# A change to a kernel

A Trainium2 kernel in raw Bass. Each change is traced through the code before it is run; then its result is given, and at the end why.

## The inputs

From the reference program:

~~~python
kernel_name = 'mk_gnn_resnorm_d1_gnn_r32_179265'
_drawn_inputs = setup_inputs
def setup_inputs(seed: int=0):
    np.random.seed(seed)
    _w = jnp.asarray
    def _rec_inputs():
        import jax
        import jax.numpy as jnp
        _gk = jax.random.key(seed)
        x = -0.0003713 + 1 * jax.random.normal(jax.random.fold_in(_gk, 1), (3125, 128), jnp.float32)
        src = jax.random.randint(jax.random.fold_in(_gk, 2), (50000,), 0, 3125, jnp.int32)
        dst = jax.random.randint(jax.random.fold_in(_gk, 3), (50000,), 0, 3125, jnp.int32)
        _o = jnp.argsort(dst, stable=True)
        src = src[_o]
        dst = dst[_o]
        return (x, src, dst)
    x, src, dst = _rec_inputs()
    def _L0_gnn_setup():
        import jax, jax.numpy as jnp
        import numpy as np
        N_NODES = 3125
        N_EDGES = 18750
        H = 128
        NUM_STEPS = 5
        key = jax.random.key(seed)
        ks = jax.random.split(key, 8)
        s = 0.05
        return {'x': jax.random.normal(ks[0], (N_NODES, H), dtype=jnp.float32), 'edge_index': jax.random.randint(ks[1], (2, N_EDGES), 0, N_NODES, dtype=jnp.int64), 'W_msg': jax.random.normal(ks[2], (H, H), dtype=jnp.float32) * s, 'b_msg': jax.random.normal(ks[3], (H,), dtype=jnp.float32) * s, 'W_ih': jax.random.normal(ks[4], (3 * H, H), dtype=jnp.float32) * s, 'W_hh': jax.random.normal(ks[5], (3 * H, H), dtype=jnp.float32) * s, 'b_ih': jax.random.normal(ks[6], (3 * H,), dtype=jnp.float32) * s, 'b_hh': jax.random.normal(ks[7], (3 * H,), dtype=jnp.float32) * s}
    _L0_gnn_all = _L0_gnn_setup()
    _L0_gnn_in = {k: v for k, v in _L0_gnn_all.items() if k in ('W_msg', 'b_msg', 'W_ih', 'W_hh', 'b_ih', 'b_hh')}
    del _L0_gnn_all
    return {'x': x, 'src': src, 'dst': dst, 'L0_gnn_W_msg': _L0_gnn_in['W_msg'], 'L0_gnn_b_msg': _L0_gnn_in['b_msg'], 'L0_gnn_W_ih': _L0_gnn_in['W_ih'], 'L0_gnn_W_hh': _L0_gnn_in['W_hh'], 'L0_gnn_b_ih': _L0_gnn_in['b_ih'], 'L0_gnn_b_hh': _L0_gnn_in['b_hh']}
def setup_inputs(seed=0):
    import zlib
    import numpy as np
    out = dict(_drawn_inputs(seed))
    spreads = {}
    factors = {}
    for name, (base, spread) in spreads.items():
        noise = np.random.default_rng([zlib.crc32(name.encode()), seed]).standard_normal(out[name].shape)
        drawn = base * np.exp(spread * noise) if base else spread * noise
        out[name] = jnp.asarray(drawn.astype(out[name].dtype))
    for name, factor in factors.items():
        out[name] = (out[name] * factor).astype(out[name].dtype)
    return out
~~~

## The kernel

This version passes the check below. Parts that the changes do not touch are left out, as marked.

~~~python
from contextlib import ExitStack
import concourse.bass as bass
from concourse import mybir
ALU = mybir.AluOpType
ACT = mybir.ActivationFunctionType
F32 = mybir.dt.float32
F32R = mybir.dt.float32r
F16 = mybir.dt.float16
BF16 = mybir.dt.bfloat16
I32 = mybir.dt.int32
U16 = mybir.dt.uint16
P = 128
H = 128
STEPS = 5
EPS = 1e-5
ROUND = 1.5 * 2.0 ** 23
GROUP = 16
RANGES = P // GROUP
WIN = 384
CHUNKS = WIN // P
REPEAT = 128
BANKS = 8
BANK = 512
PAIR = 2
LAG = 2
COUNT_BANKS = (6, 7)
RING = 3
SLOTS = 4
LINE = 32
R_BANK, Z_BANK, IN_BANK, HN_BANK = 0, 1, 2, 7
AGG_BANKS = (4, 5)
MSG_BANKS = (3, 6)
REST_BANKS = (6, 7)
def gnn_kernel(nc, x, src, dst, w_msg, b_msg, w_ih, w_hh, b_ih, b_hh, out):
    N = x.shape[0]
    E = src.shape[0]
    KT = -(-N // P)
    GT = P // GROUP
    TAIL = N - (KT - 1) * P
    GLAST = -(-TAIL // GROUP)
    KLAST = GLAST * GROUP
    NG = (KT - 1) * GT + GLAST
    SETS = 2
    GS = NG // SETS
    RB = NG * GROUP // RANGES
    HB = RB // 2
    NP = RANGES * RB
    WORDS = NP // 2
    DR = 125
    DW = E // DR
    UNITS = -(-KT // 2)
    BLOCKS = WORDS // BANK
    REST = WORDS - BLOCKS * BANK
    assert GS * SETS == NG and NP == NG * GROUP and NP >= N and DR * DW == E and REST > 0
    assert (KT - 1) % 2 == 0 and 2 * BLOCKS == COUNT_BANKS[0] and 2 * KLAST == P and WIN > 2 * REPEAT
    with ExitStack() as ctx:
        def sb(name, shape, dt):
            return ctx.enter_context(nc.sbuf_tensor(name, shape, dt))
        def sem(name):
            return ctx.enter_context(nc.semaphore(name))
        def lines(size):
            return -(-size // LINE) * LINE
        TILE = WORDS * 4
        AT_PARTS = KT * TILE
        AT_S = AT_PARTS + KT * 2 * H * 4
        STAGE = 2 * GT * HB * 4
        ARENA = lines(nc.sbuf_base)
        def at(name, shape, dt, offset):
            return nc.alloc_sbuf_tensor_at(name, shape, dt, offset=ARENA + offset)
        top = [AT_S]
        def following(name, shape, dt):
            size = 2 if dt in (F16, BF16, U16) else 4
            for n in shape[1:]:
                size *= n
            tensor = at(name, shape, dt, top[0])
            top[0] += lines(size)
            return tensor
        A = at("A", [P, KT, WORDS], F32R, 0)
# ... lines 79 to 81 left out
        parts = at("parts", [P, KT, 2, H], F32R, AT_PARTS)
        parts_f32 = parts[:, :, :, :].rearrange("p k t h -> p (k t h)").bitcast(F32).rearrange(
            "p (k t h) -> p k t h", k=KT, t=2)
# ... lines 85 to 97 left out
        first = at("first", [P, 2, WORDS], F32, AT_S)
        spread_last = at("spread_last", [P, BLOCKS, BANK], F32R, AT_S + WORDS * 4)
        spread_next = at("spread_next", [P, BLOCKS, BANK], F32R, AT_S + STAGE)
        spread_rest = at("spread_rest", [P, KT, REST], F32R, AT_S + STAGE + lines(BLOCKS * BANK * 4))
        msg32_first = at("msg32_first", [P, 2, 2, H], F32, AT_S)
        ring = at("ring", [P, SLOTS, 2, RB], F32R, AT_S)
        where = [AT_S + lines(SLOTS * 2 * RB * 4)]
        def work(name, n):
            tensor = at(name, [P, n], F32, where[0])
            where[0] += lines(n * 4)
            return tensor[:, :]
        gate_r, pre_n, cand, diff = (work(n, RB) for n in ("gate_r", "pre_n", "cand", "diff"))
# ... lines 110 to 112 left out
        assert where[0] <= top[0]
        x_nodes = at("x_nodes", [P, KT, H], F32, 0)
        w_raw = at("w_raw", [P, 7, P], F32, KT * H * 4)
        edge_at = [lines(KT * H * 4 + 7 * P * 4)]
        def prep(name, n, dt):
            tensor = at(name, [P, n], dt, edge_at[0])
            edge_at[0] += lines(n * 4)
            return tensor[:, :]
        dst_rows = prep("dst_rows", DW, I32)
        below = prep("below", NG, F32)
        thr_row = prep("thr_row", NG, F32)
        row_of = prep("row_of", SETS * DW, I32).rearrange("p (s w) -> p s w", s=SETS)
        win_dst = prep("win_dst", SETS * WIN, I32).rearrange("p (s w) -> p s w", s=SETS)
        win_src = prep("win_src", SETS * WIN, I32).rearrange("p (s w) -> p s w", s=SETS)
        key = prep("key", SETS * WIN, F32).rearrange("p (s w) -> p s w", s=SETS)
        valid = prep("valid", SETS * WIN, F32).rearrange("p (s w) -> p s w", s=SETS)
        rng = prep("rng", SETS * WIN, F32).rearrange("p (s w) -> p s w", s=SETS)
        rowin = prep("rowin", SETS * WIN, F32).rearrange("p (s w) -> p s w", s=SETS)
        place_c, place_q = prep("place_c", WIN, I32), prep("place_q", WIN, I32)
        def gen(name, n, dt=F32):
            return prep(name, n, dt)
        g_msg = gen("g_msg", KT * H).rearrange("p (k h) -> p k h", k=KT)
        g_agg, g_iota, g_hot = gen("g_agg", NP), gen("g_iota", NP), gen("g_hot", NP)
        g_src, g_c, g_q = gen("g_src", DW, I32), gen("g_c", DW, I32), gen("g_q", DW, I32)
        g_row, g_last, g_edge, g_zero = gen("g_row", DW), gen("g_last", DW), gen("g_edge", H), gen("g_zero", P)
        g_index, g_idle = gen("g_index", 1, I32), gen("g_idle", 2)
        assert edge_at[0] <= (KT - 2) * TILE
        final = at("final", [P, KT, WORDS], F32, 0)
        y = final[:, :, 0:H]
        res = final[:, :, H:2 * H]
        stats = final[:, :, 2 * H:2 * H + 6]
        mv = final[:, :, 2 * H + 8:2 * H + 10]
        std = final[:, :, 2 * H + 10:2 * H + 11]
        rstd = final[:, :, 2 * H + 12:2 * H + 13]
        assert 2 * H + 13 <= RB
        arena = sb("arena", [P, (top[0] + ARENA - nc.sbuf_base + LINE) // 4], F32)
        hT = sb("hT", [P, NP], F32)
        ident = sb("ident", [P, P], F32)
        wT = sb("wT", [P, 7, P], F32)
        bmsg = sb("bmsg", [P, H], F32)
        small = sb("small", [P, 32], F32)
        assert arena is not None
        PS = ctx.enter_context(nc.psum_tensor("PS", [P, BANKS, BANK], F32))
        bih = small[:, 0:3]
# ... lines 157 to 161 left out
        before = small[0:GS, 13:15]
# ... lines 163 to 169 left out
        flag = small[0:1, 27:28].bitcast(I32)
        h_pairs = hT[:, :].rearrange("p (i f s j) -> p i f s j", i=RANGES // 2, f=2, s=2)
        def half(b):
            return h_pairs[:, b // 2, :, b % 2, :]
        def folded(flat):
            return flat.rearrange("p (f j) -> p f j", f=2)
        def words(b):
            return b // 2 * RB, b // 2 * RB + RB
        dst_in, x_in, w_in, b_in = (sem(n) for n in ("dst_in", "x_in", "w_in", "b_in"))
# ... lines 179 to 181 left out
        starts_set, windows_in = sem("starts_set"), [sem("windows_in0"), sem("windows_in1")]
        keys_made, keys_turned, slots_kept, matched_made, matched_summed, flag_set = (
            sem(n) for n in ("keys_made", "keys_turned", "slots_kept", "matched_made", "matched_summed", "flag_set"))
# ... lines 185 to 190 left out
        h_ready, msg_made, msg32_ready, high_ready, parts_ready = (
            sem(n) for n in ("h_ready", "msg_made", "msg32_ready", "high_ready", "parts_ready"))
# ... lines 193 to 206 left out
        messages = nc.dram_tensor("messages", (N, H), F32, kind="Internal").ap()
        MU = -(-KT // 4)
        def by_place(nodes, tiles):
            whole = nodes[0:(KT - 1) * P, :].rearrange("(k q c) h -> q c k h", q=GT, c=GROUP)
            pairs = [(whole[q], tiles[q:P:GT, 0:KT - 1, :]) for q in range(GT)]
            for q in range(-(-TAIL // GROUP)):
                n = min(GROUP, TAIL - q * GROUP)
                first_node = (KT - 1) * P + q * GROUP
                pairs.append((nodes[first_node:first_node + n, :], tiles[q:q + GLAST * (n - 1) + 1:GLAST, KT - 1, :]))
            return pairs
        dst_2d = dst.rearrange("(a b) -> a b", b=DW)
        src_2d = src.rearrange("(a b) -> a b", b=DW)
        MOVES = GT + -(-TAIL // GROUP)
        def width(u):
            return min(2, KT - 2 * u)
        def groups(k):
            return GT if k < KT - 1 else GLAST
        def stores(k):
            return 16 * RANGES * (k // 2 + (2 if k == KT - 1 else 1))
        def updates_for(positions):
            return 2 * -(-positions // (2 * RB))
        def unit_needs(u):
            return updates_for(min(2 * P * (u + 1), NP))
        IN_FIRST = {3: (0, 1), 4: (2,), 5: (3, 4), 6: (5,), 7: (6, 7)}
        IN_LAST = range(9)
        AT_TILE = {P // 8 - 4: (9, 10), P // 8 - 2: (11,), P // 8: (12,)}
        def late_units(t):
            return range(8 if t == 1 else 9, UNITS)
        PIECES = UNITS
        def piece(t, b, e):
            return ((t - 1) * (RANGES // 2) + b // 2) * PIECES + e
        def piece_done(t, b, e):
            return ring_made, piece(t, b, e) + 1
        def slot_free(t, b, e):
            order, e_before = divmod(piece(t, b, e) - SLOTS, PIECES)
            if e_before == PIECES - 1:
                return agg_made, 2 * order + 2
            return ring_used, order * (PIECES - 1) + e_before + 1
        def piece_out(t, b, e):
            return ring[:, piece(t, b, e) % SLOTS, 0:width(e), :]
        def piece_in(b, e):
            lo, hi = words(b)
            return A_low[:, 2 * e:2 * e + width(e), lo:hi]
        QUADS = -(-KT // 4)
        EARLY_QUADS = 3
        IN_RANGE = {3: (0,), 5: (1, 2), 7: (3,)}
        def quad(g):
            return range(4 * g, min(4 * g + 4, KT)), (KLAST if 4 * g == KT - 1 else P)
        def msg32(t, u):
            buffer = msg32_first[:, :, :, :] if t == 0 else msg32_later
            return buffer[:, (t * UNITS + u) % 2, :, :]
        def msg_bank(t, u):
            return MSG_BANKS[(t * UNITS + u) % 2]
        block = ctx.enter_context(nc.Block())
        @block.sync
        def _(sp):
            sp.dma_start(dst_rows[0:DR, :], dst_2d).then_inc(dst_in, 16)
            sp.wait_ge(tail_zeroed, 1)
            for nodes, places in by_place(x, x_nodes):
                sp.dma_start(places, nodes).then_inc(x_in, 16)
            sp.wait_ge(flag_set, 1)
            fast = sp.value_load(flag, min_val=0, max_val=1)
            with sp.If(fast == 1):
# ... lines 270 to 298 left out
            for q in range(GT):
                sp.dma_start(whole[q], res[q:P:GT, 0:early, :]).then_inc(out_stored, 16)
            for k in range(early, KT - 1):
                sp.wait_ge(res_made, k + 1)
                sp.dma_start(out[k * P:(k + 1) * P, :].rearrange("(q c) h -> c q h", q=GT, c=GROUP),
                             res[:, k, :]).then_inc(out_stored, 16)
            sp.wait_ge(out_stored, 16 * (GT + KT - 1 - early))
        @block.gpsimd
        def _(pool):
            nc.gpsimd.memset(x_nodes[:, KT - 1, :], 0.0).then_inc(tail_zeroed, 1)
            nc.gpsimd.iota(thr_row[0:DR, :], pattern=[[GROUP, NG]], base=0, channel_multiplier=0,
                           allow_small_or_imprecise_dtypes=True)
            nc.gpsimd.iota(thr_part, pattern=[[GROUP * GS, SETS]], base=0, channel_multiplier=GROUP,
                           allow_small_or_imprecise_dtypes=True)
            nc.gpsimd.memset(ones, 1.0).then_inc(consts_made, 1)
            nc.gpsimd.memset(ident[:, :], 0.0).then_inc(zeroed, 1)
            pool.wait_ge(zeroed, 1)
            nc.gpsimd.affine_select(out=ident[:, :], in_=ident[:, :], compare_op=ALU.not_equal, fill=1.0,
                                    base=0, pattern=[[-1, P]], channel_multiplier=1).then_inc(consts_made, 1)
            nc.gpsimd.iota(iota_row, pattern=[[1, RB]], base=0, channel_multiplier=0,
                           allow_small_or_imprecise_dtypes=True)
            nc.gpsimd.iota(iota_key.rearrange("p m c -> p (m c)"), pattern=[[1, P], [0, PAIR * CHUNKS]], base=1,
                           channel_multiplier=0, allow_small_or_imprecise_dtypes=True)
            nc.gpsimd.memset(eps, EPS).then_inc(consts_made, 1)
            pool.wait_ge(rows_set, 1)
            for s in range(SETS):
                nc.gpsimd.indirect_dma_start(
                    out=row_of[0:GS, s, :], out_offset=None, in_=dst_2d,
                    in_offset=bass.IndirectOffsetOnAxis(ap=row_i[:, s:s + 1], axis=0)).then_inc(rows_in, 16)
            pool.wait_ge(starts_set, 1)
            for s in range(SETS):
                for data, to in ((dst_2d, win_dst), (src_2d, win_src)):
                    nc.gpsimd.indirect_dma_start(
                        out=to[0:GS, s, :], out_offset=None, in_=data,
                        in_offset=bass.IndirectOffsetOnAxis(ap=start_i[:, s:s + 1], axis=1)).then_inc(windows_in[s], 16)
            pool.wait_ge(flag_set, 1)
            fast = pool.value_load(flag, min_val=0, max_val=1)
            with pool.If(fast == 1):
                pool.wait_ge(n_made, RANGES)
                for t in range(1, STEPS):
                    for b in range(1, RANGES, 2):
                        for e in range(PIECES):
                            if t == STEPS - 1 and b == 3 and e == SLOTS:
                                pool.wait_ge(agg_made, (STEPS - 2) * RANGES + 2)
                                nc.gpsimd.memset(y[:, KT - 1, :], 0.0).then_inc(y_zeroed, 1)
                            if piece(t, b, e) >= SLOTS:
                                pool.wait_ge(*slot_free(t, b, e))
                            nc.gpsimd.tensor_copy(piece_out(t, b, e), piece_in(b, e)).then_inc(ring_made, 1)
            with pool.Else():
                nc.gpsimd.iota(g_iota, pattern=[[1, NP]], base=0, channel_multiplier=0,
                               allow_small_or_imprecise_dtypes=True)
                nc.gpsimd.memset(g_zero, 0.0).then_inc(gs_consts, 1)
                def hold_wait(n):
                    pool.wait_ge(gs_idle, n)
                    nc.gpsimd.tensor_tensor(g_idle[:, 1:2], g_idle[:, 0:1], g_idle[:, 0:1], ALU.add).then_inc(gs_idle, 1)
                nc.gpsimd.memset(g_idle[:, 0:1], 0.0).then_inc(gs_idle, 1)
                with pool.Fori(0, STEPS) as t:
                    pool.wait_ge(gs_msg_stored, t * (16 * MOVES) + (16 * MOVES + 16))
                    hold_wait(t * (DW + 1) + 1)
                    with pool.Fori(0, DW) as e:
                        pool.wait_ge(gs_index, t * DW + (e + 1))
                        hold_wait(t * (DW + 1) + (e + 2))
                        nc.gpsimd.indirect_dma_start(
                            out=g_edge[0:DR, :], out_offset=None, in_=messages,
                            in_offset=bass.IndirectOffsetOnAxis(ap=g_index[0:DR, :], axis=0)).then_inc(gs_edges_in, 16)
                pool.wait_ge(gs_edges_in, 16 * DW * STEPS)
                pool.wait_ge(gs_gates_made, STEPS * RANGES)
                nc.gpsimd.memset(y[:, KT - 1, :], 0.0).then_inc(y_zeroed, 1)
            pool.wait_ge(res_made, KT)
            for nodes, places in by_place(out, res)[GT:]:
                pool.dma_start(nodes, places).then_inc(tail_stored, 16)
            pool.wait_ge(tail_stored, 16 * (MOVES - GT))
        @block.tensor
        def _(pe):
            def message(t, u):
                n_before = t * UNITS + u
                if t > 0:
                    pe.wait_ge(h_ready, (t - 1) * RANGES + unit_needs(u))
                if n_before >= 2:
                    pe.wait_ge(msg32_ready, n_before - 1)
                for k in range(2 * u, 2 * u + width(u)):
                    for side in range(2 if k == KT - 1 else 1):
                        n = KLAST if k == KT - 1 else P
                        mm = pe.matmul(PS[side * n:(side + 1) * n, msg_bank(t, u), k % 2 * H:(k % 2 + 1) * H],
                                       hT[:, k * P:k * P + n], wT[:, 6, :], start=True, stop=True)
                mm.then_inc(msg_made, 1)
            def turn_back(g):
                tiles, n = quad(g)
                if g >= 2:
                    pe.wait_ge(y_made, g - 1)
                for k in tiles:
                    mm = pe.transpose(PS[0:n, MSG_BANKS[g % 2], (k % 4) * P:(k % 4 + 1) * P],
                                      hT[:, k * P:k * P + n], ident[:, :])
                mm.then_inc(out_turned, 1)
            pe.wait_ge(consts_made, 1)
            pe.wait_ge(below_made, 1)
            for s in range(SETS):
                mm = pe.matmul(PS[0:GS, 0, s:s + 1], below[0:DR, s * GS:(s + 1) * GS], ones[0:DR, :],
                               start=True, stop=True)
            mm.then_inc(rows_counted, 1)
            pe.wait_ge(consts_made, 3)
            pe.wait_ge(w_in, 48)
            for g in range(7):
                mm = pe.transpose(PS[:, 6 + g // 4, (g % 4) * P:(g % 4 + 1) * P], w_raw[:, g, :], ident[:, :])
            mm.then_inc(w_turned, 1)
            pe.wait_ge(x_in, 16 * MOVES)
            for k in range(KT):
                b = k // 4
                if k % 4 == 0 and b >= 2:
                    pe.wait_ge(x_kept, b - 1)
                n = KLAST if k == KT - 1 else P
                mm = pe.transpose(PS[:, 4 + b % 2, (k % 4) * P:(k % 4) * P + n], x_nodes[0:n, k, :], ident[0:n, 0:n])
                if k % 4 == 3 or k == KT - 1:
                    mm.then_inc(x_turned, 1)
            pe.wait_ge(w_kept, 1)
            pe.wait_ge(x_kept, -(-KT // 4))
            for u in range(len(MSG_BANKS)):
                message(0, u)
            for s in range(SETS):
                pe.wait_ge(keys_made, s + 1)
                for a, t in enumerate((key, rowin)):
                    for c in range(CHUNKS):
                        mm = pe.transpose(PS[:, (0, 1, 4, 5)[2 * s + a], c * GS:(c + 1) * GS],
                                          t[0:GS, s, c * P:(c + 1) * P], ident[0:GS, 0:GS])
                mm.then_inc(keys_turned, 1)
            pe.wait_ge(matched_made, 1)
            for s in range(SETS):
                mm = pe.matmul(PS[0:1, 7, 0:1], matched[:, s:s + 1], ones[0:GS, :], start=(s == 0), stop=(s == 1))
            mm.then_inc(matched_summed, 1)
            for u in range(len(MSG_BANKS), UNITS):
                message(0, u)
            pe.wait_ge(flag_set, 1)
            fast = pe.value_load(flag, min_val=0, max_val=1)
            with pe.If(fast == 1):
                def count(g):
                    pe.wait_ge(hots_ready, g + 1)
                    if g >= 2:
                        pe.wait_ge(count_kept, g - 1)
                    for c in range(CHUNKS):
                        mm = pe.matmul(PS[:, COUNT_BANKS[g % 2], 0:RB], hot_key[:, g // PAIR % 2, :, g % PAIR * CHUNKS + c],
                                       hot_row[:, g % RING, c, :], start=(c == 0), stop=(c == CHUNKS - 1))
                    mm.then_inc(counted, 1)
                def both_parts(k, bank, n, moving, start=False, stop=False):
                    last = 1 if k == KT - 1 else 2
                    for part in range(last):
                        mm = pe.matmul(PS[:, bank, 0:n], parts[:, k, part, :], moving,
                                       start=start and part == 0, stop=stop and part == last - 1, skip_group_check=True)
                    return mm
                def upper(k, j, stop=False):
                    return both_parts(k, j, BANK, A[:, k, j * BANK:(j + 1) * BANK], start=k == 0, stop=stop)
                def lower(k, j, buffer, stop=False):
                    return both_parts(k, BLOCKS + j, BANK, buffer[:, j, :], start=k == 0, stop=stop)
                def lower_now(k, j):
                    pe.wait_ge(spread_made, k * BLOCKS + j + 1)
                    lower(k, j, spread).then_inc(spread_used, 1)
                pe.wait_ge(parts_ready, UNITS)
                for k in range(KT):
                    for q in range(groups(k)):
# ... lines 457 to 484 left out
                for j in range(BLOCKS):
                    upper(KT - 1, j, stop=True).then_inc(first_made, 1)
                both_parts(KT - 1, REST_BANKS[0], REST, A[:, KT - 1, BLOCKS * BANK:WORDS], stop=True).then_inc(first_made, 1)
                pe.wait_ge(rest_made, 2)
                both_parts(KT - 1, REST_BANKS[1], REST, spread_rest[:, KT - 1, :], stop=True).then_inc(first_made, 1)
                for j in range(BLOCKS):
                    pe.wait_ge(last_made, j + 1)
                    lower(KT - 1, j, spread_last, stop=True).then_inc(first_made, 1)
                def gates(t, b, units=()):
                    done = t * RANGES + b
# ... lines 495 to 519 left out
                    pe.matmul(PS[:, HN_BANK, 0:RB], wT[:, 5, :], hb, start=True, stop=True)
                    pe.matmul(PS[:, IN_BANK, 0:RB], wT[:, 2, :], gb, start=True, stop=True).then_inc(n_made, 1)
                for b in range(RANGES):
                    gates(0, b, IN_FIRST.get(b, ()))
# ... lines 524 to 536 left out
                def step(t):
                    last = t == STEPS - 1
                    for b in range(RANGES):
# ... lines 540 to 542 left out
                        for k in range(KT):
                            if b == 0:
# ... lines 545 to 548 left out
                                if k % 2 == 0:
                                    pe.wait_ge(parts_ready, t * UNITS + k // 2 + 1)
                            if b > 0 and k == KT // 2:
                                gates(t, b - 1)
# ... lines 553 to 567 left out
            with pe.Else():
                pe.wait_ge(gs_consts, 1)
                pe.wait_ge(h_ready, RANGES)
                with pe.Fori(0, STEPS) as t:
# ... lines 572 to 594 left out
                    for b in range(RANGES):
# ... lines 596 to 600 left out
                        pe.matmul(PS[:, 4, 0:RB], wT[:, 5, :], hb, start=True, stop=True)
                        pe.matmul(PS[:, 5, 0:RB], wT[:, 2, :], gb, start=True, stop=True).then_inc(gs_gates_made, 1)
                pe.wait_ge(h_ready, STEPS * RANGES + RANGES)
                for g in range(QUADS):
                    turn_back(g)
        @block.scalar
        def _(act):
# ... lines 608 to 610 left out
            act.dma_start(bmsg[:, :], bass.AP(tensor=b_msg.tensor, offset=b_msg.offset,
                                              ap=[[0, P], [1, H]])).then_inc(b_in, 16)
            with nc.allow_non_contiguous_dma(reason="biases to partitions, 384 numbers each"):
                act.dma_start(bih, b_ih.rearrange("(g p) -> p g", p=P)).then_inc(b_in, 16)
                act.dma_start(bhh, b_hh.rearrange("(g p) -> p g", p=P)).then_inc(b_in, 16)
            act.wait_ge(w_turned, 1)
            nc.scalar.activation(wT[:, 0:4, :], PS[:, 6, :].rearrange("p (g h) -> p g h", g=4), ACT.Copy)
            nc.scalar.activation(wT[:, 4:7, :], PS[:, 7, 0:3 * P].rearrange("p (g h) -> p g h", g=3),
                                 ACT.Copy).then_inc(w_kept, 1)
            for b in range(-(-KT // 4)):
                n = min(4 * P, NP - 4 * b * P)
                act.wait_ge(x_turned, b + 1)
                nc.scalar.activation(hT[:, 4 * b * P:4 * b * P + n], PS[:, 4 + b % 2, 0:n],
                                     ACT.Copy).then_inc(x_kept, 1)
            def high_part(t, u):
                w = width(u)
                act.wait_ge(msg32_ready, t * UNITS + u + 1)
                if w == 2:
                    nc.scalar.activation(parts[:, 2 * u:2 * u + 2, 0, :], msg32(t, u), ACT.Copy).then_inc(high_ready, 1)
                else:
                    nc.scalar.activation(parts[0:KLAST, KT - 1, 0, :], msg32(t, u)[0:KLAST, 0, :], ACT.Copy)
                    nc.scalar.activation(parts[KLAST:P, KT - 1, 1, :], msg32(t, u)[KLAST:P, 0, :],
                                         ACT.Copy).then_inc(high_ready, 1)
            def deviation(first_quad, past):
                for g in range(first_quad, past):
                    tiles, n = quad(g)
                    a, z = tiles[0], tiles[-1] + 1
                    act.wait_ge(mv_made, z)
                    last = nc.scalar.activation(std[0:n, a:z, 0], mv[0:n, a:z, 1], ACT.Sqrt, bias=eps[0:n, :])
                    last.then_inc(std_made, 1)
            def keep_slots(s):
                act.wait_ge(keys_turned, s + 1)
                nc.scalar.activation(
                    keyT[:, s * GS * CHUNKS:(s + 1) * GS * CHUNKS].rearrange("p (g c) -> p c g", c=CHUNKS),
                    PS[:, (0, 4)[s], 0:CHUNKS * GS].rearrange("p (c g) -> p c g", c=CHUNKS),
                    ACT.Copy).then_inc(slots_kept, 1)
                nc.scalar.activation(
                    rowT[s][:, :].rearrange("p (g c) -> p c g", c=CHUNKS),
                    PS[:, (1, 5)[s], 0:CHUNKS * GS].rearrange("p (c g) -> p c g", c=CHUNKS),
                    ACT.Copy).then_inc(slots_kept, 1)
            keep_slots(0)
            keep_slots(1)
            for u in range(UNITS):
                high_part(0, u)
            act.wait_ge(consts_made, 3)
            act.wait_ge(flag_set, 1)
            fast = act.value_load(flag, min_val=0, max_val=1)
            with act.If(fast == 1):
                def keep_count(k, q):
                    g = k * GT + q
                    act.wait_ge(counted, g + 1)
                    nc.scalar.activation(stage_high[:, k % 2, q, :], PS[:, COUNT_BANKS[g % 2], 0:HB], ACT.Copy)
                    nc.scalar.activation(stage_low[:, k % 2, q, :], PS[:, COUNT_BANKS[g % 2], HB:RB],
                                         ACT.Copy).then_inc(count_kept, 1)
                def spread_block(k, j):
                    if k:
                        act.wait_ge(spread_used, (k - 1) * BLOCKS + j + 1)
                    nc.scalar.activation(spread[:, j, :], A_low[:, k, j * BANK:(j + 1) * BANK],
                                         ACT.Copy).then_inc(spread_made, 1)
                for k in range(KT):
                    if k >= LAG:
# ... lines 672 to 678 left out
                for j in range(BLOCKS):
                    nc.scalar.activation(spread_last[:, j, :], A_low[:, KT - 1, j * BANK:(j + 1) * BANK],
                                         ACT.Copy).then_inc(last_made, 1)
                for which, j, ready in ((0, 0, 1), (0, 2, 3), (1, 0, 6), (1, 2, 8)):
                    act.wait_ge(first_made, ready)
                    nc.scalar.activation(first[:, which, j * BANK:(j + 1) * BANK], PS[:, which * BLOCKS + j, :],
                                         ACT.Copy).then_inc(kept_by_act, 1)
                def keep_agg(t, b):
                    done = (t - 1) * RANGES + b
                    act.wait_ge(agg_made, done + 1)
                    act.wait_ge(n_made, done + RANGES - 1)
                    nc.scalar.activation(agg[b % 2], PS[:, AGG_BANKS[b % 2], 0:RB], ACT.Copy).then_inc(agg_kept, 1)
                def sigmoids(t, b):
                    done = t * RANGES + b
                    act.wait_ge(rz_made, done + 1)
                    if done:
                        act.wait_ge(n_half, done)
                    nc.scalar.activation(gate_r, PS[:, R_BANK, 0:RB], ACT.Sigmoid, bias=brz[:, 0:1])
                    if done >= 2:
                        act.wait_ge(zd_made, done - 1)
                    nc.scalar.activation(gate_z[b % 2], PS[:, Z_BANK, 0:RB], ACT.Sigmoid, bias=brz[:, 1:2]).then_inc(rz_ready, 1)
                def candidate(t, b):
                    done = t * RANGES + b
                    act.wait_ge(pre_ready, done + 1)
                    if done:
                        act.wait_ge(h_ready, done)
                    nc.scalar.activation(cand, pre_n, ACT.Tanh, bias=bih[:, 2:3]).then_inc(cand_ready, 1)
# ... lines 706 to 736 left out
            with act.Else():
                act.sem_inc(h_ready, RANGES)
                with act.Fori(0, STEPS) as t:
                    act.wait_ge(gs_summed, t + 1)
                    last = nc.scalar.activation(g_agg.rearrange("p (r c) -> p r c", r=RANGES), PS[:, :, 0:RB], ACT.Copy)
                    last.then_inc(gs_agg_kept, 1)
                    for b in range(RANGES):
# ... lines 744 to 750 left out
        def _(dve):
            order = [0]
            def link(ins):
                order[0] += 1
                ins.then_inc(prep_chain, 1)
                dve.wait_ge(prep_chain, order[0])
            dve.wait_ge(dst_in, 16)
            link(nc.vector.tensor_copy(first_dst, dst_rows[0:DR, 0:1]))
            def message(t, u):
                w = width(u)
                n_before = t * UNITS + u
                dve.wait_ge(msg_made, n_before + 1)
                if n_before >= 2:
                    dve.wait_ge(parts_ready, n_before - 1)
                nc.vector.tensor_tensor(msg32(t, u)[:, 0:w, :],
                                        PS[:, msg_bank(t, u), 0:w * H].rearrange("p (k h) -> p k h", k=w),
                                        bmsg[:, :].unsqueeze(1).to_broadcast([P, w, H]),
                                        ALU.add).then_inc(msg32_ready, 1)
            def low_part(t, u):
                dve.wait_ge(high_ready, t * UNITS + u + 1)
                if width(u) == 2:
                    nc.vector.tensor_tensor(parts[:, 2 * u:2 * u + 2, 1, :], msg32(t, u),
                                            parts_f32[:, 2 * u:2 * u + 2, 0, :], ALU.subtract).then_inc(parts_ready, 1)
                else:
                    nc.vector.tensor_tensor(parts[KLAST:P, KT - 1, 0, :], msg32(t, u)[KLAST:P, 0, :],
                                            parts_f32[KLAST:P, KT - 1, 1, :], ALU.subtract).then_inc(parts_ready, 1)
            def both(t, units):
                for u in units:
                    if u == units[0]:
                        message(t, u)
                    if u < units[-1]:
                        message(t, u + 1)
                    low_part(t, u)
            def statistics(g):
                tiles, n = quad(g)
# ... lines 786 to 788 left out
                nc.vector.tensor_tensor(y[0:n, a:z, :], y[0:n, a:z, :],
                                        PS[0:n, MSG_BANKS[g % 2], 0:(z - a) * P].rearrange("p (k h) -> p k h", h=P),
                                        ALU.add).then_inc(y_made, 1)
                dve.wait_ge(y_made, g + 1)
# ... lines 793 to 798 left out
            def norm(first_quad, past):
                for g in range(first_quad, past):
                    tiles, n = quad(g)
                    a, z = tiles[0], tiles[-1] + 1
                    dve.wait_ge(std_made, g + 1)
                    nc.vector.reciprocal(rstd[0:n, a:z, 0], std[0:n, a:z, 0]).then_inc(rstd_made, 1)
                dve.wait_ge(rstd_made, past)
                for g in range(first_quad, past):
                    tiles, n = quad(g)
                    for k in tiles:
                        nc.vector.tensor_scalar(res[0:n, k, :], y[0:n, k, :], mv[0:n, k, 0:1], rstd[0:n, k, 0:1],
                                                ALU.subtract, ALU.mult).then_inc(res_made, 1)
            dve.wait_ge(consts_made, 1)
            nc.vector.tensor_scalar(below[0:DR, :], thr_row[0:DR, :], first_dst, None, ALU.is_gt).then_inc(below_made, 1)
            dve.wait_ge(rows_counted, 1)
            link(nc.vector.tensor_scalar(row_f, PS[0:GS, 0, 0:SETS], -1.0, 0.0, ALU.add, ALU.max))
            nc.vector.tensor_copy(row_i, row_f).then_inc(rows_set, 1)
            dve.wait_ge(b_in, 48)
            nc.vector.tensor_tensor(brz, bih[:, 0:2], bhh[:, 0:2], ALU.add)
            dve.wait_ge(rows_in, 32)
# ... lines 819 to 823 left out
            link(nc.vector.scalar_tensor_tensor(out=start_f, in0=row_f, scalar=float(DW), in1=before,
                                                op0=ALU.mult, op1=ALU.add))
            nc.vector.tensor_scalar(start_i, start_f, float(E - WIN), None, ALU.min).then_inc(starts_set, 1)
            for s in range(SETS):
                v2 = rng[0:GS, s, :]
                d, r, k, v, a, w = (t[0:GS, s, :] for t in (win_dst, win_src, key, valid, rng, rowin))
                r2, r3 = place_c[0:GS, :], place_q[0:GS, :]
                dve.wait_ge(windows_in[s], 32)
                link(nc.vector.tensor_scalar(k, d, thr_part[:, s:s + 1], None, ALU.subtract))
                link(nc.vector.tensor_scalar(v, k, 0.0, None, ALU.is_ge))
                link(nc.vector.scalar_tensor_tensor(out=v, in0=k, scalar=float(GROUP), in1=v, op0=ALU.is_lt,
                                                    op1=ALU.mult, accum_out=matched[:, s:s + 1]))
                link(nc.vector.tensor_scalar(r2, r, GROUP - 1, None, ALU.bitwise_and))
                link(nc.vector.tensor_scalar(r3, r, 4, GT - 1, ALU.logical_shift_right, ALU.bitwise_and))
                link(nc.vector.scalar_tensor_tensor(out=w, in0=r2, scalar=float(GT - 1), in1=r, op0=ALU.mult, op1=ALU.add))
                link(nc.vector.scalar_tensor_tensor(out=w, in0=r3, scalar=-float(GROUP - 1), in1=w, op0=ALU.mult,
                                                    op1=ALU.add))
                link(nc.vector.scalar_tensor_tensor(out=v2, in0=r, scalar=float((KT - 1) * P), in1=r2, op0=ALU.is_ge,
                                                    op1=ALU.mult))
                link(nc.vector.scalar_tensor_tensor(out=w, in0=v2, scalar=-float(GT - GLAST), in1=w, op0=ALU.mult,
                                                    op1=ALU.add))
                link(nc.vector.tensor_scalar(a, w, -(RB - 1) / 2, 1.0 / RB, ALU.add, ALU.mult))
                link(nc.vector.tensor_scalar(a, a, ROUND, None, ALU.add))
                link(nc.vector.tensor_scalar(a, a, ROUND, None, ALU.subtract))
                link(nc.vector.scalar_tensor_tensor(out=w, in0=a, scalar=-float(RB), in1=w, op0=ALU.mult, op1=ALU.add))
                link(nc.vector.scalar_tensor_tensor(out=k, in0=a, scalar=float(GROUP), in1=k, op0=ALU.mult, op1=ALU.add))
                last = nc.vector.scalar_tensor_tensor(out=k, in0=k, scalar=1.0, in1=v, op0=ALU.add, op1=ALU.mult)
                last.then_inc(keys_made, 1)
                dve.wait_ge(keys_made, s + 1)
            for s in range(SETS):
                link(nc.vector.scalar_tensor_tensor(out=rng[0:GS, s, 0:WIN - REPEAT], in0=win_dst[0:GS, s, REPEAT:WIN],
                                                    scalar=0.0, in1=win_dst[0:GS, s, 0:WIN - REPEAT], op0=ALU.add,
                                                    op1=ALU.is_equal, accum_out=repeats[:, s:s + 1]))
            nc.vector.tensor_tensor(matched, matched, repeats, ALU.subtract).then_inc(matched_made, 1)
            both(0, range(UNITS // 2))
            dve.wait_ge(matched_summed, 1)
            nc.vector.tensor_scalar(flag, PS[0:1, 7, 0:1], float(E), None, ALU.is_equal).then_inc(flag_set, 1)
            both(0, range(UNITS // 2, UNITS))
            dve.wait_ge(slots_kept, 2 * SETS)
            dve.wait_ge(x_kept, -(-KT // 4))
            dve.wait_ge(consts_made, 3)
            dve.wait_ge(flag_set, 1)
            fast = dve.value_load(flag, min_val=0, max_val=1)
            with dve.If(fast == 1):
                def one_hots(g):
                    if g >= RING:
                        dve.wait_ge(counted, g - RING + 1)
                    if g % PAIR == 0:
                        nc.vector.tensor_tensor(
                            hot_key[:, g // PAIR % 2, :, :], iota_key,
                            keyT[:, g * CHUNKS:(g + PAIR) * CHUNKS].unsqueeze(1).to_broadcast([P, P, PAIR * CHUNKS]),
                            ALU.is_equal)
                    column = g % GS * CHUNKS
                    for c in range(CHUNKS):
                        last = nc.vector.tensor_scalar(hot_row[:, g % RING, c, :], iota_row,
                                                       rowT[g // GS][:, column + c:column + c + 1], None, ALU.is_equal)
                    last.then_inc(hots_ready, 1)
                for g in range(NG):
# ... lines 882 to 894 left out
                def before_tanh(t, b):
                    done = t * RANGES + b
                    dve.wait_ge(n_made, done + 1)
                    dve.wait_ge(rz_ready, done + 1)
                    if done:
                        dve.wait_ge(cand_ready, done)
                    nc.vector.scalar_tensor_tensor(out=pre_n, in0=PS[:, HN_BANK, 0:RB], scalar=bhh[:, 2:3], in1=gate_r,
                                                   op0=ALU.add, op1=ALU.mult).then_inc(n_half, 1)
                    dve.wait_ge(n_half, done + 1)
                    nc.vector.tensor_tensor(pre_n, PS[:, IN_BANK, 0:RB], pre_n, ALU.add).then_inc(pre_ready, 1)
                def less_cand(t, b):
                    dve.wait_ge(cand_ready, t * RANGES + b + 1)
                    nc.vector.tensor_tensor(folded(diff), half(b), folded(cand), ALU.subtract).then_inc(d_made, 1)
                def times_z(t, b):
                    dve.wait_ge(d_made, t * RANGES + b + 1)
                    nc.vector.tensor_tensor(diff, gate_z[b % 2], diff, ALU.mult).then_inc(zd_made, 1)
                def new_h(t, b):
                    dve.wait_ge(zd_made, t * RANGES + b + 1)
                    nc.vector.tensor_tensor(half(b), folded(cand), folded(diff), ALU.add).then_inc(h_ready, 1)
                def after_tanh(t, b):
                    less_cand(t, b)
                    times_z(t, b)
                    new_h(t, b)
# ... lines 918 to 960 left out
            with dve.Else():
# ... lines 962 to 981 left out
                with dve.Fori(0, STEPS) as t:
# ... lines 983 to 992 left out
                    with dve.Fori(0, DW) as e:
                        dve.wait_ge(gs_used, t * DW + (e + 1))
                        nc.vector.tensor_copy(g_index[0:DR, :], dst_rows[0:DR, bass.ds(e, 1)]).then_inc(gs_index, 1)
                        nc.vector.tensor_scalar(g_hot[0:DR, :], g_iota[0:DR, :], g_row[0:DR, bass.ds(e, 1)], None,
                                                ALU.is_equal).then_inc(gs_hot, 1)
                    for b in range(RANGES):
                        c = t * RANGES
# ... lines 1000 to 1005 left out
                        dve.wait_ge(gs_cand_ready, c + (b + 1))
                        nc.vector.tensor_tensor(diff, hb, cand, ALU.subtract).then_inc(gs_d_made, 1)
                        dve.wait_ge(gs_d_made, c + (b + 1))
                        nc.vector.tensor_tensor(diff, gate_z[0], diff, ALU.mult).then_inc(gs_zd_made, 1)
# ... lines 1010 to 1014 left out
_INS = ['x', 'src', 'dst', 'L0_gnn_W_msg', 'L0_gnn_b_msg', 'L0_gnn_W_ih', 'L0_gnn_W_hh', 'L0_gnn_b_ih', 'L0_gnn_b_hh']
def kernel(**inputs):
# ... lines 1017 to 1022 left out
    for name in _INS:
        a = _np.ascontiguousarray(inputs[name])
        arrays[f"in_{name}"] = a
        args.append(nc.dram_tensor(f"in_{name}", a.shape, _mybir.dt.from_np(a.dtype), kind="ExternalInput").ap())
    args.append(nc.dram_tensor("out", inputs['x'].shape, _mybir.dt.float32, kind="ExternalOutput").ap())
# ... lines 1028 to 1031 left out
~~~

## The check

Each version is built for the chip and then run in the instruction-level simulator with its race detector on. The run must end, and the outputs must be finite and agree with the reference within bounds. A version can fail by a data race, a semaphore race, a deadlock, NaN or inf, wrong values, a read of memory that it has not written, or a refusal by the build. The simulator fills memory that was never written with NaN and refuses most reads of bytes that still belong to an earlier tile.

## Change 1, to the kernel above

~~~diff
--- before.py
+++ after.py
@@ -129,6 +129,8 @@
         rng = prep("rng", SETS * WIN, F32).rearrange("p (s w) -> p s w", s=SETS)
         rowin = prep("rowin", SETS * WIN, F32).rearrange("p (s w) -> p s w", s=SETS)
         place_c, place_q = prep("place_c", WIN, I32), prep("place_q", WIN, I32)
+        ones_row = at("ones_row", [1, P], F32, edge_at[0])
+        edge_at[0] += lines(P * 4)
         def gen(name, n, dt=F32):
             return prep(name, n, dt)
         g_msg = gen("g_msg", KT * H).rearrange("p (k h) -> p k h", k=KT)
@@ -311,6 +313,7 @@
             nc.gpsimd.iota(thr_part, pattern=[[GROUP * GS, SETS]], base=0, channel_multiplier=GROUP,
                            allow_small_or_imprecise_dtypes=True)
             nc.gpsimd.memset(ones, 1.0).then_inc(consts_made, 1)
+            nc.gpsimd.memset(ones_row[:, :], 1.0)
             nc.gpsimd.memset(ident[:, :], 0.0).then_inc(zeroed, 1)
             pool.wait_ge(zeroed, 1)
             nc.gpsimd.affine_select(out=ident[:, :], in_=ident[:, :], compare_op=ALU.not_equal, fill=1.0,
@@ -331,6 +334,16 @@
                     nc.gpsimd.indirect_dma_start(
                         out=to[0:GS, s, :], out_offset=None, in_=data,
                         in_offset=bass.IndirectOffsetOnAxis(ap=start_i[:, s:s + 1], axis=1)).then_inc(windows_in[s], 16)
+            for u in range(UNITS):
+                u = u
+                pool.wait_ge(msg32_ready, u + 1)
+                if width(u) == 2:
+                    nc.gpsimd.tensor_tensor(parts[:, 2 * u:2 * u + 2, 1, :], msg32(0, u),
+                                            parts_f32[:, 2 * u:2 * u + 2, 0, :], ALU.subtract).then_inc(parts_ready, 1)
+                    continue
+                pool.wait_ge(parts_ready, u)
+                nc.gpsimd.tensor_tensor(parts[KLAST:P, KT - 1, 0, :], msg32(0, u)[KLAST:P, 0, :],
+                                        parts_f32[KLAST:P, KT - 1, 1, :], ALU.subtract).then_inc(parts_ready, 1)
             pool.wait_ge(flag_set, 1)
             fast = pool.value_load(flag, min_val=0, max_val=1)
             with pool.If(fast == 1):
@@ -379,8 +392,10 @@
                 for k in range(2 * u, 2 * u + width(u)):
                     for side in range(2 if k == KT - 1 else 1):
                         n = KLAST if k == KT - 1 else P
-                        mm = pe.matmul(PS[side * n:(side + 1) * n, msg_bank(t, u), k % 2 * H:(k % 2 + 1) * H],
-                                       hT[:, k * P:k * P + n], wT[:, 6, :], start=True, stop=True)
+                        to = PS[side * n:(side + 1) * n, msg_bank(t, u), k % 2 * H:(k % 2 + 1) * H]
+                        mm = pe.matmul(to, hT[:, k * P:k * P + n], wT[:, 6, :], start=True, stop=t > 0)
+                        if t == 0:
+                            mm = pe.matmul(to, ones_row[:, 0:n], bmsg[0:1, :], start=False, stop=True)
                 mm.then_inc(msg_made, 1)
             def turn_back(g):
                 tiles, n = quad(g)
@@ -412,7 +427,8 @@
                     mm.then_inc(x_turned, 1)
             pe.wait_ge(w_kept, 1)
             pe.wait_ge(x_kept, -(-KT // 4))
-            for u in range(len(MSG_BANKS)):
+            pe.wait_ge(b_in, 48)
+            for u in range(UNITS):
                 message(0, u)
             for s in range(SETS):
                 pe.wait_ge(keys_made, s + 1)
@@ -425,8 +441,6 @@
             for s in range(SETS):
                 mm = pe.matmul(PS[0:1, 7, 0:1], matched[:, s:s + 1], ones[0:GS, :], start=(s == 0), stop=(s == 1))
             mm.then_inc(matched_summed, 1)
-            for u in range(len(MSG_BANKS), UNITS):
-                message(0, u)
             pe.wait_ge(flag_set, 1)
             fast = pe.value_load(flag, min_val=0, max_val=1)
             with pe.If(fast == 1):
@@ -648,10 +662,21 @@
                     rowT[s][:, :].rearrange("p (g c) -> p c g", c=CHUNKS),
                     PS[:, (1, 5)[s], 0:CHUNKS * GS].rearrange("p (c g) -> p c g", c=CHUNKS),
                     ACT.Copy).then_inc(slots_kept, 1)
+            def first_message(u):
+                u = u
+                n, w = (P, 2) if width(u) == 2 else (KLAST, 1)
+                act.wait_ge(msg_made, u + 1)
+                made = PS[:, msg_bank(0, u), 0:w * H].rearrange("p (k h) -> p k h", k=w)
+                nc.scalar.activation(parts[0:n, 2 * u:2 * u + w, 0, :], made[0:n], ACT.Copy)
+                if n < P:
+                    nc.scalar.activation(parts[n:P, 2 * u:2 * u + w, 1, :], made[n:P], ACT.Copy)
+                if u >= 2:
+                    act.wait_ge(parts_ready, u - 1)
+                nc.scalar.activation(msg32(0, u)[:, 0:w, :], made, ACT.Copy).then_inc(msg32_ready, 1)
+            for u in range(UNITS):
+                first_message(u)
             keep_slots(0)
             keep_slots(1)
-            for u in range(UNITS):
-                high_part(0, u)
             act.wait_ge(consts_made, 3)
             act.wait_ge(flag_set, 1)
             fast = act.value_load(flag, min_val=0, max_val=1)
@@ -767,7 +792,7 @@
                                         bmsg[:, :].unsqueeze(1).to_broadcast([P, w, H]),
                                         ALU.add).then_inc(msg32_ready, 1)
             def low_part(t, u):
-                dve.wait_ge(high_ready, t * UNITS + u + 1)
+                dve.wait_ge(high_ready, (t - 1) * UNITS + u + 1)
                 if width(u) == 2:
                     nc.vector.tensor_tensor(parts[:, 2 * u:2 * u + 2, 1, :], msg32(t, u),
                                             parts_f32[:, 2 * u:2 * u + 2, 0, :], ALU.subtract).then_inc(parts_ready, 1)
@@ -855,10 +880,8 @@
                                                     scalar=0.0, in1=win_dst[0:GS, s, 0:WIN - REPEAT], op0=ALU.add,
                                                     op1=ALU.is_equal, accum_out=repeats[:, s:s + 1]))
             nc.vector.tensor_tensor(matched, matched, repeats, ALU.subtract).then_inc(matched_made, 1)
-            both(0, range(UNITS // 2))
             dve.wait_ge(matched_summed, 1)
-            nc.vector.tensor_scalar(flag, PS[0:1, 7, 0:1], float(E), None, ALU.is_equal).then_inc(flag_set, 1)
-            both(0, range(UNITS // 2, UNITS))
+            nc.vector.tensor_scalar(flag, PS[0:1, 7, 0:1], float(E+1), None, ALU.is_equal).then_inc(flag_set, 1)
             dve.wait_ge(slots_kept, 2 * SETS)
             dve.wait_ge(x_kept, -(-KT // 4))
             dve.wait_ge(consts_made, 3)
~~~

### Trace

1. The hunks, in order.
- `ones_row` is a new [1, P] F32 tensor at `edge_at[0]`, which then moves by 512 bytes.
- Pool adds a memset of `ones_row`.
- Pool adds a UNITS loop that makes the low parts of step 0 and increments `parts_ready`.
- PE `message` splits its matmul at t == 0, adding a ones × bias matmul.
- PE waits `b_in` 48 and runs all `message(0, u)` before the key transposes; the later message loop goes.
- ACT adds `first_message` (PSUM to `parts` and `msg32`, increment of `msg32_ready`) before `keep_slots`; `high_part(0, u)` goes.
- DVE `low_part` waits `high_ready` counted from t − 1.
- DVE drops `both(0, ...)`, and `flag` compares against `float(E+1)`.

2. Space. KT = 25, TAIL = 53, GLAST = 4, KLAST = 64, NG = 196, RB = 392, NP = 3136, WORDS = 1568, TILE = 6272. Before the new tensor the offset is 12800 + 3584 + 1600 + 800 + 800 + 3200 + 18432 + 3072 = 44288. `ones_row` takes 44288–44800, and the g_ tensors then end at 104320. The assert allows 23 × 6272 = 144256, so it holds.

3. Is `ones_row` written before PE reads it? The memset carries no increment, but it precedes `memset(eps, EPS).then_inc(consts_made, 1)`, the third increment, and PE passes `wait_ge(consts_made, 3)` before any message. The Trainium skill says the Pool instruction completes when all eight cores have signalled, and each core takes its own share in order. Partition 0 belongs to core 0, whose share of the eps memset follows its share of this one. The bytes are in place.

4. The bias matmul. `to` is written with start=True, stop=False, then by `ones_row[:, 0:n]` × `bmsg[0:1, :]` with start=False. Contraction is one partition in both operands, both are F32, and both start at partition 0. The output is [n, 128], the same as the first. The second matmul follows immediately on the same columns, so the bits it meets are set and it adds. The next tile's start clears bits in the same bank, but the previous tile's group is finished by then. For k = 24 the two sides write partitions 0–63 and 64–127, whole quadrants. `bmsg` is covered by `b_in` 48, which is three DMAs of 16. Legal and correct.

5. PSUM reuse in the messages. Units alternate banks 3 and 6. At u = 2 PE waits `msg32_ready` 1; at u = 12 it waits 11. ACT's increment sits on the last of its reads of that bank, after the high-part copy in FIFO order. Bank 6 earlier held the turned weights, closed by `w_kept`; x used 4 and 5, closed by `x_kept`. No shared bank is touched by PE and ACT at once.

6. ACT shapes. For u < 12: n = 128, w = 2, `parts[:, 2u:2u+2, 0, :]` from `made` [128, 2, 128]. For u = 12: n = 64, w = 1, `parts[0:64, 24:25, 0]` and `parts[64:128, 24:25, 1]`. All match.

7. Is `msg32` overwritten too early? ACT at u = 2 waits `parts_ready` 1, at u = 12 it waits 11; Pool's increment u − 1 follows its read of unit u − 2, the previous owner of that buffer. Pool waits `msg32_ready` u + 1, and the high part precedes that ACT instruction. Pool's operands are all SBUF, so the ban on PSUM does not bite. Its last unit reads partitions 64–127 of part 1, which ACT wrote, and writes part 0.

8. Can the engines wait on each other in a ring? PE's messages need ACT, ACT needs Pool, and Pool reaches its loop after `starts_set`. DVE gives that after `rows_counted`, `b_in` and `rows_in`, none of which needs a message. DVE's `matched_summed` wait needs PE past messages and keys; `keys_made` needs only windows. ACT's `keep_slots` needs `keys_turned`, which PE issues after its messages. The graph has no ring.

9. The flag. `float(E+1)` is 50001, exact in fp32. The original equality with E selected the fast branch when every edge is matched once with no repeat. Could the sum be 50001? Each edge that matches a row's group is counted at most once and repeats only subtract, so it cannot exceed 50000. Therefore `flag` is 0 on every engine and all take `Else`. Is that a wrong result? The branch is a full general computation: per-edge gathers from `messages`, one-hot sums, gates, then the same residual and norm. It does not depend on windows matching, so wrong values do not follow.

10. Does the general branch lean on something removed? `parts_ready`, `high_ready` and `msg32_ready` appear in none of its printed lines. ACT releases `h_ready` with `act.sem_inc(h_ready, RANGES)`. PE `gates` in that branch and lines 572–594, 962–1005 are partly left out. The changed `low_part` count is used only by the fast branch, which is not entered.

11. Banks at the turn into `Else`. PE's first writes there follow `gs_consts` 1 and `h_ready` 8. The printed Pool increment `memset(g_zero, 0.0).then_inc(gs_consts, 1)` comes after Pool waited `msg32_ready` 13, so ACT's reads of banks 3 and 6 are over. ACT's `keep_slots` reads of 0, 1, 4, 5 now come last on ACT, where high parts came last before. In the printed lines their order against PE rests on `act.sem_inc`; the Trainium skill warns that an increment on a sequencer-only instruction may fire before earlier engine work completes. `slots_kept` 4 is awaited by DVE before its `If`, so whatever DVE signals to PE also covers it, on lines left out. A possible race, unproven.

12. SBUF at the turn. Work buffers such as `pre_n` reuse the AT_S area after the 12544-byte ring; DVE and ACT wait `consts_made` 3 first. `msg32_first` ends at AT_S + 2048, inside the ring, which the general branch's printed lines do not use. `ones_row` falls in tile 7 of `final` (43904 on), written only at the end, after PE's `out_turned`, so PE's reads are long past.

13. The general loop's length is DW × STEPS = 400 × 5 = 2000 gathers. Its semaphore targets in the Pool lines are consistent: `gs_index` t·400 + e + 1 matches one DVE increment per trip, and `hold_wait` advances 401 per step, after one initial memset. The run is long but ends.

14. Weighing. Nothing certain to fail was found. The change forces the general branch, which should still deliver the reference result, slowly. The riskiest new access is PE's `ones_row` read, closed by `pe.wait_ge(consts_made, 3)`. What remains is the unseen general branch: first a race at its entry, then run length or an error in it. The forecast is a pass.

Verdict before the run: it passes the check (chance of passing: 69 in 100).

### Result

The version failed with a data race.

~~~text
RaceCondition: Serialization hazard (Pool instruction with Q7 core 4 reading SBUF partitions 64-79 then Pool instruction with Q7 core 0 reading SBUF partitions 64-79): the earlier instruction completes at semaphore $113 >= 32 and engine Pool has only waited for $113 >= 0 when the current instruction issues; two Q7 cores both reading, or both writing, the same 16 SBUF partitions at the same time can corrupt data and hang the Pool engine (seen on trn2 hardware). Make the Pool engine wait for the earlier instruction's completion before it issues the current one.
Earlier instruction:
I-485 :  PL DMACopy out=[dt.int32@win_src_82_set:[[768, 98], [1, 384]]] in=[dt.int32@in_src_set:[[400, 125], [1, 400]], dt.int32@small_set+25:[[32, 98], [1, 1]], R[Pool_last_index_483]] queue=qPoolDynamic mode=Copy oob_is_err=True cce_op=AluOpType.bypass single_packet=False ant_dge_precooked=False  update:S[windows_in0]+=16
Current instruction:
I-518 :  PL TensorTensor wait:S[parts_ready]>=12 out=[dt.float32r@parts_50_set+415744:[[6400, 64], [1, 128]]] in=[dt.float32@msg32_first_64_set+32768:[[512, 64], [1, 128]], dt.float32@parts_50_set+415872:[[6400, 64], [1, 128]]] op=AluOpType.subtract  update:S[parts_ready]++1
~~~

## Trying a fix

The message pairs I-485, the `win_src` gather for s = 0, with I-518, the added Pool subtract for u = 12. The gather reads its offsets in `small` from partition 0, so partitions 64-79 belong to core 4. I-518 starts at KLAST = 64, so core 0 reads them. Its wait `parts_ready` >= 12 covers the earlier subtracts, but Pool never waits for `windows_in0`, whose two gathers reach 32. A repair can wait for both window semaphores before that subtract. The same slip follows it: `iota(g_iota, ...)` writes 64-79 with core 4 unless Pool waits for `parts_ready` 13. Dropping `both(0, range(UNITS // 2))` also cut the chain `high_ready` to `flag_set`, which had placed `keep_slots` before PE's `Else`; PE may need `slots_kept` 4 there.

~~~diff
--- before.py
+++ after.py
@@ -342,7 +342,10 @@
                                             parts_f32[:, 2 * u:2 * u + 2, 0, :], ALU.subtract).then_inc(parts_ready, 1)
                     continue
+                for s in range(SETS):
+                    pool.wait_ge(windows_in[s], 32)
                 pool.wait_ge(parts_ready, u)
                 nc.gpsimd.tensor_tensor(parts[KLAST:P, KT - 1, 0, :], msg32(0, u)[KLAST:P, 0, :],
                                         parts_f32[KLAST:P, KT - 1, 1, :], ALU.subtract).then_inc(parts_ready, 1)
+            pool.wait_ge(parts_ready, UNITS)
             pool.wait_ge(flag_set, 1)
             fast = pool.value_load(flag, min_val=0, max_val=1)
@@ -581,4 +584,5 @@
                     turn_back(g)
             with pe.Else():
+                pe.wait_ge(slots_kept, 2 * SETS)
                 pe.wait_ge(gs_consts, 1)
                 pe.wait_ge(h_ready, RANGES)
~~~

Both gathers of each set must land before the shifted subtract, and that subtract must finish before Pool goes on. Every target is a full count: 32, 13 and 4. The gathers need only `starts_set`, and `slots_kept` needs nothing from PE's `Else`, so no ring forms. The new risk is the general branch, now entered and partly unprinted: another lost order or a wrong bank could show there. A pass is somewhat more likely than not. Chance of passing: 70 in 100.

The patched version passed the check.

The run confirms that the reported pair is ordered and that the general branch, still forced by `float(E+1)`, passes in the simulator; it was not run on a chip. The `windows_in` waits cure the reported fault by waiting for the gathers' completion, giving up Pool's overlap of its last subtraction with the gathers. No run tested alone the `parts_ready` 13 or `slots_kept` 4 wait. "PE may need `slots_kept` 4 there" guesses at PE's left-out `Else` lines.

## Why change 1 failed

The deciding rule comes from the message: two Q7 cores must not both read, or both write, the same 16 partitions at once, and Pool must wait for the earlier instruction's completion. The twelve earlier subtractions start at partition 0, so each core keeps its own block there. Before the change this subtraction ran on DVE, which also waits for the windows.

The hazard itself is real on trn2. Whether this run meets it is unclear: the Trainium skill gives each Q7 strict FIFO and completion only after all eight cores, so the wait on the earlier subtractions suggests that core 4 had left the gather. That does not settle it for a gather's offset reads (not run).

The trace in hindsight. Step 7 went wrong. It noted that Pool's "last unit reads partitions 64–127 of part 1", but tested only buffer order and the PSUM ban. It did not ask whether earlier Pool work must have completed first. The printed code gave a sign: `pool.wait_ge(parts_ready, u)` stands only before the instruction that starts at `KLAST`. Just above the loop stand four gathers on `start_i` whose `windows_in` the failing version's Pool never waits for. Listing the neighbours on Pool, with their start partitions and completion semaphores, would have exposed the pair, given the checker's rule on cores.

Step 3 used the map of cores to partitions, but only for start 0. Step 14 then called PE's `ones_row` read the riskiest new access; the patched version keeps that read unchanged, and the access that failed was Pool's last subtraction.

Step 12 claims too much when it says that this part of `final` is written only after PE's `out_turned`. `statistics` adds PSUM to `y` in place, so `y` must be filled before that, and the lines that fill it are left out. The patched version shows no fault there.

Step 9's arithmetic holds: `float(E+1)` cannot be met, so the general branch is forced. The patched version keeps that comparison and passes, as step 9 expected of the branch. Step 11's possible race at the entry to `Else` remains unproven: the patched version adds a PE wait there, and no run entered the branch without it.

To carry over. When a change moves work onto Pool with operands that start above partition 0, map its Q7 cores from that start and check that Pool is held, by a wait or an explicit drain, until the completion of every earlier Pool instruction, gathers included, in which a different core also reads, or also writes, the same partitions. Check the later Pool instructions against the moved one in the same way.
